# A change to a kernel

A Trainium2 kernel in raw Bass. Each change is traced through the code before it is run; then its result is given, and at the end why.

## The inputs

From the reference program:

~~~python
kernel_name = 'mk_recurrent_d1_jaxref_r4_9e49bf'
~~~

The reference program's inputs, by name, type and shape:

~~~text
L0_attn_hidden_states: float32 [4, 512, 512]
L0_attn_slope_rate: float32 [16, 1, 1]
L0_attn_w_qkv: float32 [6144, 512]
L0_attn_w_gate: float32 [2048, 512]
L0_attn_w_out: float32 [512, 2048]
L0_attn_norm_w: float32 [2048]
L0_ffn_router_weight: float32 [64, 512]
L0_ffn_router_bias: float32 [64]
L0_ffn_expert_bias: float32 [64, 512]
~~~

## The kernel

This version passes the check below. Parts that the changes do not touch are left out, as marked.

~~~python
from contextlib import ExitStack
import concourse.bass as bass
from concourse import mybir
F32 = mybir.dt.float32
F32R = mybir.dt.float32r
ALU = mybir.AluOpType
ACT = mybir.ActivationFunctionType
AX = mybir.AxisListType
NB = 4
T = 512
H = 512
NH = 16
HD = 128
NE = 64
C = 128
NPAIR = NH // 2
CYC = 2 * NPAIR
SLOTS = 28
# ... lines 19 to 22 left out
NXT = 4
X11, X21, X22, XT1, XT2, XT3, XT4 = range(7)
A11, A12, AS1, AS2, AS3, AS4, A22 = range(7)
PROD = {1: (A11, X11), 2: (A12, X21), 3: (AS4, X22), 4: (A22, XT4), 5: (AS1, XT1), 6: (AS2, XT2), 7: (AS3, XT3)}
GV, GQ0, GG, GQ1 = range(4)
def build(nc, x, wp, nw, slope, rw, rb, eb, out):
    with ExitStack() as ctx:
        def sb(name, shape, dt=F32):
            return ctx.enter_context(nc.sbuf_tensor(name, shape, dt))
        def pb(name):
# ... lines 33 to 38 stand in the diff
        WL = sb("WL", [128, 2, 7 * 256], F32R)
        STG = sb("STG", [128, 3, 1024])
        ST = sb("ST", [128, 1024])
        OH = sb("OH", [128, 1024], F32R)
        OL = sb("OL", [128, 1024], F32R)
        Y = sb("Y", [128, 2, 4, H])
        Q = sb("Q", [128, 2, T])
        K = sb("K", [128, 2, T])
        G = sb("G", [128, 2, 2, T])
        VT = sb("VT", [128, 2, 2, T])
# ... lines 49 to 51 left out
        KV = sb("KV", [128, 3, C])
        SQ = sb("SQ", [128, T])
        GH = sb("GH", [128, 2, 2, T], F32R)
        GL = sb("GL", [128, 2, 2, T], F32R)
        SS = sb("SS", [128, 2, T])
        DQ = sb("DQ", [128, NH, DQW])
        XR = sb("XR", [128, NXT, H])
# ... lines 59 to 63 left out
        WT = sb("WT", [128, 2, T], F32R)
# ... lines 65 to 70 left out
        ident = sb("ident", [128, 128])
        ones = sb("ones", [128, 4])
        half_ = sb("half_", [128, 4])
        ik = sb("ik", [128, 1])
        NW = sb("NW", [128, NH])
# ... lines 76 to 81 left out
        rs = sb("rs", [128, 2, 4, 2])
        nb = sb("nb", [128, 4])
        sv = sb("sv", [128, 4])
        rr = sb("rr", [128, 2, 4])
        BA = pb("BA")
        BS = [pb("BS0"), pb("BS1")]
        BD = pb("BD")
        PS = pb("PS")
        PT = pb("PT")
        PO = pb("PO")
        PX = pb("PX")
        prog = {e: [] for e in ("pe", "act", "dve", "pool", "sp")}
        waited = {e: {} for e in prog}
        done = {e: sem(f"s_{e}") for e in ("pe", "act", "dve", "pool")}
        count = {s.name: 0 for s in done.values()}
        def dsem(name):
            s = sem(name)
# ... lines 99 to 104 stand in the diff
        s_nw = dsem("s_nw")
        s_rw = dsem("s_rw")
        s_rb = dsem("s_rb")
        s_eb = dsem("s_eb")
        s_out = [dsem(f"s_out{i}") for i in range(NXT)]
        def raw(e, f):
            prog[e].append(f)
        def op(e, f):
            s = done[e]
            count[s.name] += 1
            prog[e].append(lambda eng: f(eng).then_inc(s, 1))
            return s, count[s.name]
        def dma(s, f):
            count[s.name] += 16
            prog["sp"].append(lambda eng: f(eng).then_inc(s, 16))
            return s, count[s.name]
        def wait(e, *tokens):
            for t in tokens:
                if t and t[1] > waited[e].get(t[0].name, 0):
                    waited[e][t[0].name] = t[1]
                    prog[e].append(lambda eng, t=t: eng.wait_ge(t[0], t[1]))
        def f32(ap):
            return ap.bitcast(F32)
        def mm3(eng, o, ah, al, bh, bl_, first, last, skip=False):
            eng.matmul(o, ah, bh, start=first, stop=False, skip_group_check=skip)
            eng.matmul(o, ah, bl_, start=False, stop=False, skip_group_check=skip)
            return eng.matmul(o, al, bh, start=False, stop=last, skip_group_check=skip)
        zero = P[:, 1, :]
        ixq = P[:, 0, 0:DQW]
        tk = {}
# ... lines 135 to 140 left out
            def pe(e):
                for b in BS:
                    e.matmul(b[:, :], zero[:, 0:128], zero, start=True, stop=True)
                for _ in range(WARM):
                    i = e.matmul(PX[:, 0:128], zero[:, 0:128], zero[:, 0:128], start=True, stop=True)
                return i
# ... lines 147 to 198 left out
        xr_free = [None] * NXT
        xr_next = [0]
        def x_tile(b, t, *more):
            k = xr_next[0] % NXT
            xr_next[0] += 1
            wait("sp", xr_free[k], *more)
            return XR[:, k, :], dma(s_x[k], lambda e: e.dma_start(XR[:, k, :], x[b, t * 128:(t + 1) * 128, :])), k
        def x_stats(h, t, tiles):
            wait("dve", tk.get("rs"))
            for i, (ap, tok, k) in enumerate(tiles):
                wait("dve", tok)
                a = op("dve", lambda e, i=i, ap=ap: e.bn_stats(st6[:, i, :], ap))
            wait("dve", a)
            for i in range(2):
                a = op("dve", lambda e, i=i: e.bn_aggr(mv[:, h, t, i, :], st6[:, i, :]))
            wait("dve", a)
            a = op("dve", lambda e: e.tensor_scalar(ve[:, :], mv[:, h, t, :, 1], LN_EPS, None, ALU.add))
            wait("pool", a, tk["half"])
            tk["rs"] = tk["rs", h, t] = op("pool", lambda e: e.tensor_tensor(
                rs[:, h, t, :], ve[:, :], half_[:, 0:2], ALU.pow))
# ... lines 219 to 221 left out
        def x_norm(h, t, tiles):
            (a0, tok0, _), (a1, tok1, _) = tiles
            wait("dve", tk["rs", h, t], tok0)
            a = op("dve", lambda e: e.scalar_tensor_tensor(nb[:, t:t + 1], mv[:, h, t, 1, 0:1], -1.0,
                                                           rs[:, h, t, 1:2], ALU.mult, ALU.mult))
            n0 = normed(h, t, 0, a0, a0)
            wait("act", a, tok1, tk["rs", h, t])
            n1 = op("act", lambda e: e.activation(a1, a1, ACT.Identity, bias=nb[:, t:t + 1],
                                                  scale=rs[:, h, t, 1:2]))
            tk["xn", h, t] = (n0, n1)
        def x_turn(h, t, tiles, banks, low="dve"):
            turned = []
            wait("pe", tk["ident"])
            for i, (ap, tok, k) in enumerate(tiles):
                bank, free = banks[i]
                wait("pe", tk["xn", h, t][i], *[f for f in free if f])
                def pe(e, ap=ap, bank=bank):
                    for kt in range(4):
                        s = slice(kt * 128, (kt + 1) * 128)
                        m = e.transpose(bank[:, s], ap[:, s], ident[:, :])
                    return m
# ... lines 243 to 248 left out
            tt = (K[:, :, :] if second else VT[:, 0, :, :]).rearrange("p a (k n) -> p (a k) n", k=4)
            at_ = VT[:, 1, t % 2, :].rearrange("p (k n) -> p k n", k=4)
            wait("act", turned[0], tk.get("x_old"), tk.get(("at", t % 2)), tk.get("vt_old"))
            ca = op("act", lambda e: e.activation(at_, a, ACT.Copy))
            ha = op("act", lambda e: e.activation(XH[:, 0:4, s], a, ACT.Copy))
            wait("dve", turned[1], ca, tk.get(("tt", second)), tk.get("vt_old"))
# ... lines 255 to 260 left out
            t4 = op("dve", lambda e: e.tensor_tensor(tt[:, 6:8, :], a[:, 2:4, :], tt[:, 2:4, :], ALU.subtract))
            t3 = op("dve", lambda e: e.tensor_tensor(tt[:, 4:6, :], tt[:, 2:4, :], at_[:, 0:2, :], ALU.subtract))
            la = op("dve", lambda e: e.tensor_tensor(XL[:, 0:4, s], a, f32(XH[:, 0:4, s]), ALU.subtract))
            wait("dve", hb)
            lb = op("dve", lambda e: e.tensor_tensor(XL[:, 4:6, s], b[:, 2:4, :], f32(XH[:, 4:6, s]), ALU.subtract))
            wait("act", t3)
            ht = op("act", lambda e: e.activation(XH[:, 6:14, s], tt, ACT.Copy))
            wait(low, ht)
            lt = op(low, lambda e: e.tensor_tensor(XL[:, 6:14, s], tt, f32(XH[:, 6:14, s]), ALU.subtract))
            tk["at", t % 2] = t3
# ... lines 271 to 281 stand in the diff
            src = STG[:, n % 3, :]
            a11, a12, a21, a22 = (src[:, i * 256:(i + 1) * 256] for i in range(4))
            s1, s2, s3, s4 = (ST[:, i * 256:(i + 1) * 256] for i in range(4))
            wait("pool", tk["stg", n], tk.get("st_h"), tk.get("st_l"))
            a = op("pool", lambda e: e.tensor_tensor(s1, a21, a22, ALU.add))
            op("pool", lambda e: e.tensor_tensor(s3, a11, a21, ALU.subtract))
            wait("pool", a)
            a = op("pool", lambda e: e.tensor_tensor(s2, s1, a11, ALU.subtract))
# ... lines 290 to 292 left out
        W_PARTS = [(0, 2, "stg", 0, 2), (2, 5, "s3", 0, 3), (5, 6, "s4", 3, 4), (6, 7, "stg", 3, 4)]
        def w_parts(g, which):
# ... lines 295 to 297 left out
            for i in which:
                b0, b1, of, s0, s1 = W_PARTS[i]
                dst = slice(b0 * 256, b1 * 256)
                src = (STG[:, n % 3, :] if of == "stg" else ST)[:, s0 * 256:s1 * 256]
                old = [tk.get(("prod", g - 2, q)) for q, (wb, _) in PROD.items() if b0 <= wb < b1]
                wait("act", tk["stg", n] if of == "stg" else tk[of, g], *old)
                a = op("act", lambda e, dst=dst, src=src: e.activation(WH[:, u, dst], src, ACT.Copy))
                if of != "stg":
                    tk["st_h"] = a
                wait("pool", a)
                a = op("pool", lambda e, dst=dst, src=src: e.tensor_tensor(
                    WL[:, u, dst], src, f32(WH[:, u, dst]), ALU.subtract))
                if of != "stg":
                    tk["st_l"] = a
                for b in range(b0, b1):
                    tk["w", g, b] = a
                if i == 3:
# ... lines 315 to 337 stand in the diff
            u = g % 2
            wb, xb = PROD[q]
            chain = BS[g % 2]
# ... lines 341 to 348 stand in the diff
                wait("pe", *tk.get("bd_free", ()))
            elif q in (6, 2):
                wait("pe", tk["seed", g])
            elif q == 7:
                wait("pe", tk["u2", g])
            elif q == 3:
                wait("pe", tk["c22", g])
            elif q == 4:
                wait("pe", tk["u3", g])
            def pe(e):
                for kt in range(2):
                    w = slice(wb * 256 + kt * 128, wb * 256 + (kt + 1) * 128)
                    i = mm3(e, bank[:, :], WH[:, u, w], WL[:, u, w], XH[:, 2 * xb + kt, :], XL[:, 2 * xb + kt, :],
# ... lines 362 to 367 stand in the diff
            elif q == 6:
                later.append((keep_u2, (g, chain, d)))
            elif q == 2:
                tk["ba_free"] = evict(g, 0, 0, BA, d)
            elif q == 7:
                dst = place(g, 1, 1)
                wait("act", d, *place_free(g, 1, 1))
                tk["u3", g] = a = op("act", lambda e: e.activation(dst, chain[:, :], ACT.Copy))
                wait("dve", a, tk["prod", g, 5])
                tk["c22", g] = op("dve", lambda e: e.tensor_tensor(dst, dst, BD[:, :], ALU.add))
                later.append((evict, (g, 1, 1, None, tk["c22", g])))
            elif q == 3:
                dst = place(g, 0, 1)
                wait("dve", d, tk["u2", g])
                a = op("dve", lambda e: e.tensor_tensor(dst, dst, BD[:, :], ALU.add))
                tk["bd_free"] = (a,)
                evict(g, 0, 1, None, a)
            elif q == 4:
                tk["bs_free", g % 2] = evict(g, 1, 0, chain, d)
        def keep_u2(g, chain, d):
# ... lines 388 to 409 stand in the diff
            wait("act", tok)
            if bank is not None:
                wait("act", *[t for t in place_free(g, o, b) if t])
            a = op("act", lambda e: e.activation(dst, src, func))
            if k == GV:
                tk["vt", c, o, b] = a
            elif k == GG:
# ... lines 417 to 420 left out
        def chunk(k):
            return slice(k * C, (k + 1) * C)
        def v_turn(c, r, b):
            wait("pe", tk["vt", c, r, b], tk["ident"], *tk.get("px", ()))
            def pe(e):
                for t in range(4):
                    m = e.transpose(PX[:, chunk(t)], VT[:, r, b, chunk(t)], ident[:, :])
                return m
            d = op("pe", pe)
            tk["vt_read", r, b] = d
            wait("act", d, tk.get(("v_read", b)))
            a = op("act", lambda e: e.activation(V[:, b, :, :], PX[:, :].rearrange("p (t n) -> p t n", t=4), ACT.Copy))
            tk["v", c, r, b] = a
# ... lines 434 to 446 stand in the diff
                DQ[:, h, 0:C].unsqueeze(1).to_broadcast([128, 4, C]), ALU.mult))
# ... lines 448 to 460 stand in the diff
            h = 2 * (c % NPAIR) + r
            wait("pe", tk["kd"], tk["v", c, r, b])
            def pe(e):
                for i in range(3):
                    m = e.matmul(PT[:, chunk(i)], KD[:, chunk(i)], V[:, b, i, :], start=True, stop=True)
                return m
            tk["state"] = s = op("pe", pe)
            past = DQ[:, h, 2 * C - 1:2 * C]
            wait("dve", s, tk.get("inter"), tk["dq", h // 4])
            a = op("dve", lambda e: e.tensor_copy(KV[:, 0, :], PT[:, chunk(0)]))
            for i in (1, 2):
                wait("dve", a)
                a = op("dve", lambda e, i=i: e.scalar_tensor_tensor(KV[:, i, :], KV[:, i - 1, :], past,
                                                                    PT[:, chunk(i)], ALU.mult, ALU.add))
            tk["kv"] = a
# ... lines 476 to 485 stand in the diff
            tk["q_read", b] = (d,)
            wait("dve", d)
            o = PO[:, C:4 * C].rearrange("p (k m) -> p k m", k=3)
            tk["scaled"] = op("dve", lambda e: e.tensor_tensor(
                o, o, DQ[:, h, C:2 * C].unsqueeze(1).to_broadcast([128, 3, C]), ALU.mult))
        def intra(c, r, b):
            wait("pe", tk["scaled"], tk["p", b], tk["v", c, r, b])
            def pe(e):
                for k in range(4):
                    m = e.matmul(PO[:, chunk(k)], V[:, b, k, :], P[:, b, chunk(k)], start=False, stop=True,
                                 skip_group_check=True)
                return m
# ... lines 498 to 516 stand in the diff
                a = op("pool", lambda e: e.tensor_copy(SS[:, b, :], SQ[:, :]))
            else:
# ... lines 519 to 543 stand in the diff
            wait("dve", a)
# ... lines 545 to 552 stand in the diff
            def pe(e):
                for n, (kt, i) in enumerate(terms):
                    w = RX[:, kt, :, :].rearrange("p k e -> p (k e)")
                    e.matmul(PX[:, :], w, XH[:, i, :], start=(n == 0), stop=False)
                    m = e.matmul(PX[:, :], w, XL[:, i, :], start=False, stop=(n == len(terms) - 1))
                return m
            d = op("pe", pe)
            wait("act", d, tk["rb"], tk.get("lg_read"), tk["router"])
            tk["lg"] = op("act", lambda e: e.activation(LG[:, :], PX[:, :], ACT.Identity, bias=RB[:, 0:1]))
            tk["px"] = (tk["lg"],)
        def ffn_exp(b):
            wait("pe", tk["lg"], *tk.get("px", ()))
            def pe(e):
                for t in range(4):
                    m = e.transpose(PX[:, t * 128:(t + 1) * 128], LG[:, t * 128:(t + 1) * 128], ident[:, :])
                return m
            d = op("pe", pe)
            src = PX[:, :].rearrange("p (t k e) -> p t k e", t=4, k=2)
            wait("dve", d)
            dve_chain(lambda e: e.tensor_copy(SC[:, :, :], src[:, :, 0, :]))
            tk["px"] = (dve_chain(lambda e: e.tensor_tensor(SC[:, :, :], SC[:, :, :], src[:, :, 1, :], ALU.add)),)
# ... lines 574 to 578 left out
        def ffn_scores(b):
# ... lines 580 to 590 left out
        def ffn_weights(b):
            wait("dve", tk["l"], tk.get(("sw_read", b)))
# ... lines 593 to 597 left out
        def ffn_turn(b):
            wait("pe", tk["wx"], *tk.get("px", ()))
            def pe(e):
                for t in range(4):
                    s = slice(t * 128, (t + 1) * 128)
                    m = e.transpose(PX[:, s], LG[:, s], ident[:, :])
                return m
            d = op("pe", pe)
            tk["lg_read"] = d
            wait("act", d, tk.get(("wt_read", b)))
# ... lines 608 to 631 stand in the diff
                e.matmul(PX[:, :], w, EH[:, :], start=True, stop=False)
                return e.matmul(PX[:, :], w, EL[:, :], start=False, stop=True)
            d = op("pe", pe)
            tk["wt_read", b] = d
            wait("dve", d, n)
            a = op("dve", lambda e: e.scalar_tensor_tensor(dst, dst, sw[:, b, t:t + 1], PX[:, :], ALU.mult, ALU.add))
# ... lines 638 to 656 stand in the diff
        def inserts(s):
            for f, a in at.pop(s, ()):
                f(*a)
        later = []
        def flush():
            while later:
                f, a = later.pop(0)
# ... lines 664 to 700 stand in the diff
                    s = SLOTS * c + 7 * k
                    plan(s + 2, w_sums, g + 2)
                    plan(s + 3, w_parts, g + 2, (0,))
# ... lines 704 to 741 stand in the diff
                if t < 2:
                    tile_of[0, t] = [(spots[2 * t + i], dma(s_xs[2 * t + i], lambda e, t=t, i=i: e.dma_start(
                        spots[2 * t + i], x[i, t * 128:(t + 1) * 128, :])), None) for i in range(2)]
                else:
                    load_tiles(0, t)
                if t == 0:
                    tk["sl"] = dma(s_sl, lambda e: e.dma_start(SL[:, :], slope.partition_broadcast(128)))
                if t == 1:
                    w_load(0)
# ... lines 751 to 779 left out
        w_parts(1, (0, 1, 2, 3))
        tk["ba_free"], tk["bd_free"] = first_free[0][0], (first_free[0][1],)
        tk["px"], tk["po"] = (first_free[1][0],), (first_free[1][1],)
        tk["g_read", 0, 0] = tk["g_read", 0, 1] = tk["g_read", 1, 0] = tk["g_read", 1, 1] = tk["xa", 0, 3]
        for g in range(4 * CYC):
# ... lines 785 to 794 stand in the diff
                if i == 4:
                    flush()
# ... lines 797 to 827 stand in the diff
        with nc.Block() as block:
            @block.tensor
            def _(eng):
                for f in prog["pe"]:
                    f(eng)
            @block.scalar
            def _(eng):
# ... lines 835 to 837 left out
            def _(eng):
# ... lines 839 to 841 left out
            def _(eng):
# ... lines 843 to 845 left out
            def _(eng):
                for f in prog["sp"]:
                    f(eng)
def layout(a):
    import numpy as np
    def tiles(w):
        return w.T.reshape(4, 128, w.shape[0]).transpose(1, 0, 2).reshape(128, -1)
    rb = np.asarray(a["L0_ffn_router_bias"])
    qkv, gate, wo = (np.asarray(a[f"L0_attn_w_{n}"]) for n in ("qkv", "gate", "out"))
    heads = qkv.reshape(NH, 3, HD, H)
    wp = np.empty((NPAIR, 5, 128, 1024), qkv.dtype)
    for p in range(NPAIR):
        h0, h1 = 2 * p, 2 * p + 1
        wp[p, 0] = np.concatenate([tiles(heads[h0, 2]), tiles(heads[h1, 2])], 1)
        wp[p, 1] = np.concatenate([tiles(heads[h0, 0]), tiles(heads[h0, 1])], 1)
        wp[p, 2] = np.concatenate([tiles(gate[h * HD:(h + 1) * HD]) for h in (h0, h1)], 1)
        wp[p, 3] = np.concatenate([tiles(heads[h1, 0]), tiles(heads[h1, 1])], 1)
        wp[p, 4] = np.concatenate([wo[:, h * HD:(h + 1) * HD].T for h in (h0, h1)], 1)
# ... lines 864 to 872 left out
def kernel(**inputs):
# ... lines 874 to 878 left out
    for name, a in layout(inputs).items():
        arrays[f"in_{name}"] = a = np.ascontiguousarray(a)
        args.append(nc.dram_tensor(f"in_{name}", a.shape, mybir.dt.from_np(a.dtype), kind="ExternalInput").ap())
# ... lines 882 to 885 left out
~~~

## The check

Each version is built for the chip and then run in the instruction-level simulator with its race detector on. The run must end, and the outputs must be finite and agree with the reference within bounds. A version can fail by a data race, a semaphore race, a deadlock, NaN or inf, wrong values, a read of memory that it has not written, or a refusal by the build. The simulator fills memory that was never written with NaN and refuses most reads of bytes that still belong to an earlier tile.

## Change 1, to the kernel above

~~~diff
--- before.py
+++ after.py
@@ -33,6 +33,9 @@
             return ctx.enter_context(nc.psum_tensor(name, [128, 512], F32))
         def sem(name):
             return ctx.enter_context(nc.semaphore(name))
+        dxh = nc.dram_tensor("dxh", (128, 14, T), F32, kind="Internal").ap()
+        dxl = nc.dram_tensor("dxl", (128, 14, T), F32, kind="Internal").ap()
+        dgd = nc.dram_tensor("dgd", (NB, T, H), F32, kind="Internal").ap()
         XH = sb("XH", [128, 14, T], F32R)
         XL = sb("XL", [128, 14, T], F32R)
         WH = sb("WH", [128, 2, 7 * 256], F32R)
@@ -99,6 +102,13 @@
             count[s.name] = 0
             return s
         s_x = [dsem(f"s_x{i}") for i in range(NXT)]
+        s_xb = [dsem(f"s_xb{i}") for i in range(7)]
+        s_us = dsem("s_us")
+        s_gl = [dsem(f"s_gl{i}") for i in range(NXT)]
+        s_gs = [dsem(f"s_gs{i}") for i in range(NXT)]
+        s_tx = [dsem(f"s_tx{i}") for i in range(8)]
+        s_tg = [dsem(f"s_tg{i}") for i in range(8)]
+        s_to = [dsem(f"s_to{i}") for i in range(8)]
         s_xs = [dsem(f"s_xs{i}") for i in range(4)]
         s_stg = [dsem(f"s_stg{i}") for i in range(3)]
         s_sl = dsem("s_sl")
@@ -271,11 +281,15 @@
             tk["tt", second] = lt
             tk["xa", h, t], tk["xt", h, t] = lb, lt
             return la, lb
+        def kind(g):
+            c, k = divmod(g, 4)
+            return (GV, GQ0, GQ1, GG)[k] if c == CYC - 1 else k
         stg_free = [None, None, None]
         def w_load(n):
             c, k = divmod(n, 5)
             wait("sp", *(stg_free[n % 3] or ()))
-            tk["stg", n] = dma(s_stg[n % 3], lambda e: e.dma_start(STG[:, n % 3, :], wp[c % NPAIR, k]))
+            tk["stg", n] = dma(s_stg[n % 3], lambda e: e.dma_start(
+                STG[:, n % 3, :], wp[c % NPAIR, kind(4 * c + k) if k < 4 else k]))
         def w_sums(g):
             c, k = divmod(g, 4)
             n = 5 * c + k
@@ -315,23 +329,21 @@
                     stg_free[n % 3] = (a,)
                     if n + 3 < 5 * CYC:
                         w_load(n + 3)
-        def o_parts(c):
+        def o_parts(c, r):
             n = 5 * c + 4
-            p = c % NPAIR
+            h = 2 * (c % NPAIR) + r
+            s = slice(r * 512, (r + 1) * 512)
             wait("act", tk["stg", n], tk["nw"], tk.get(("y", c - 1, 0, 3)), tk.get(("y", c - 1, 1, 3)))
             wait("dve", tk["stg", n], tk["nw"])
-            for r in range(2):
-                s = slice(r * 512, (r + 1) * 512)
-                h = 2 * p + r
-                a = op("act", lambda e, s=s, h=h: e.activation(OH[:, s], STG[:, n % 3, s], ACT.Copy,
-                                                               scale=NW[:, h:h + 1]))
-                wait("dve", a)
-                a = op("dve", lambda e, s=s, h=h: e.scalar_tensor_tensor(
-                    OL[:, s], STG[:, n % 3, s], NW[:, h:h + 1], f32(OH[:, s]), ALU.mult, ALU.subtract))
+            a = op("act", lambda e: e.activation(OH[:, s], STG[:, n % 3, s], ACT.Copy, scale=NW[:, h:h + 1]))
+            wait("dve", a)
+            a = op("dve", lambda e: e.scalar_tensor_tensor(
+                OL[:, s], STG[:, n % 3, s], NW[:, h:h + 1], f32(OH[:, s]), ALU.mult, ALU.subtract))
             tk["o", c] = a
-            stg_free[n % 3] = (a,)
-            if n + 3 < 5 * CYC:
-                w_load(n + 3)
+            if r:
+                stg_free[n % 3] = (a,)
+                if n + 3 < 5 * CYC:
+                    w_load(n + 3)
         def product(g, q):
             c, k = divmod(g, 4)
             h = c // NPAIR
@@ -341,8 +353,11 @@
             bank = BA if q in (1, 2) else BD if q in (5, 3) else chain
             first = q in (1, 5)
             wait("pe", tk["w", g, wb])
-            for t in range(4):
-                wait("pe", tk["xa" if xb < 3 else "xt", h, t])
+            if h:
+                wait("pe", tk["xb", xb])
+            else:
+                for t in range(4):
+                    wait("pe", tk["xa" if xb < 3 else "xt", h, t])
             if q == 1:
                 wait("pe", tk.get("ba_free"))
             elif q == 5:
@@ -362,6 +377,8 @@
                             first and kt == 0, q in (2, 3, 4) and kt == 1, True)
                 return i
             tk["prod", g, q] = d = op("pe", pe)
+            if h == 0 and c == NPAIR - 1 and k == 3:
+                x_block(xb, d)
             if q == 1:
                 wait("act", d, tk.get(("bs_free", g % 2)))
                 tk["seed", g] = op("act", lambda e: e.activation(chain[:, :], BA[:, :], ACT.Copy))
@@ -388,22 +405,28 @@
             dst = place(g, 0, 1)
             wait("act", d, *place_free(g, 0, 1))
             tk["u2", g] = op("act", lambda e: e.activation(dst, chain[:, :], ACT.Copy))
+        def q_at(c, r, b):
+            return STG[:, 2, b * T:(b + 1) * T] if c == CYC - 1 and r else Q[:, b, :]
+        def k_at(c, r, b):
+            return ST[:, b * T:(b + 1) * T] if c == CYC - 1 and r else K[:, b, :]
         def place(g, o, b):
-            k = g % 4
+            k = kind(g)
             if k == GV:
                 return VT[:, o, b, :]
             if k == GG:
                 return G[:, o, b, :]
-            return (K if o else Q)[:, b, :]
+            return (k_at if o else q_at)(g // 4, int(k == GQ1), b)
         def place_free(g, o, b):
-            k = g % 4
+            k = kind(g)
             if k == GV:
                 return tk.get(("vt_read", o, b), ()), *tk.get("tt_read", ())
             if k == GG:
                 return (tk.get(("g_read", o, b), ()),)
+            if k == GQ1 and g // 4 == CYC - 1:
+                return (tk["st_h"], tk["st_l"]) if o else stg_free[2]
             return *tk.get(("k_read" if o else "q_read", b), ()), *tk.get("tt_read", ())
         def evict(g, o, b, bank, tok):
-            c, k = divmod(g, 4)
+            c, k = g // 4, kind(g)
             dst = place(g, o, b)
             func = ACT.Sigmoid if k == GG else ACT.Silu
             src = dst if bank is None else bank[:, :]
@@ -434,13 +457,15 @@
             tk["px"] = (a,)
         def scores(c, r, b):
             h = 2 * (c % NPAIR) + r
+            q, kk = q_at(c, r, b), k_at(c, r, b)
             wait("pe", tk["q", c, r, b], tk["k", c, r, b], *tk.get("ps", ()))
             def pe(e):
                 for k in range(4):
-                    m = e.matmul(PS[:, chunk(k)], K[:, b, chunk(k)], Q[:, b, chunk(k)], start=True, stop=True)
+                    m = e.matmul(PS[:, chunk(k)], kk[:, chunk(k)], q[:, chunk(k)], start=True, stop=True)
                 return m
             d = op("pe", pe)
             tk["score", b] = d
+            tk["k_read", b] = (d, tk.get(("turned", b)))
             wait("dve", d, tk["dq", h // 4], tk.get(("p_read", b)), tk["ixq"])
             tk["p", b] = op("dve", lambda e: e.tensor_tensor(
                 P[:, b, :].rearrange("p (k m) -> p k m", k=4), PS[:, :].rearrange("p (k m) -> p k m", k=4),
@@ -448,13 +473,15 @@
             tk["ps"] = (tk["p", b],)
         def k_turn(c, r, b):
             h = 2 * (c % NPAIR) + r
+            kk = k_at(c, r, b)
             wait("pe", tk["k", c, r, b], tk["ident"], *tk.get("pt", ()))
             def pe(e):
                 for i in range(3):
-                    m = e.transpose(PT[:, chunk(i)], K[:, b, chunk(i)], ident[:, :])
+                    m = e.transpose(PT[:, chunk(i)], kk[:, chunk(i)], ident[:, :])
                 return m
             d = op("pe", pe)
-            tk["k_read", b] = (d, tk["score", b])
+            tk["turned", b] = d
+            tk["k_read", b] = (d, tk.get(("score", b)))
             wait("act", d, tk["ke"], tk.get("state"))
             tk["kd"] = op("act", lambda e: e.activation(KD[:, :], PT[:, 0:3 * C], ACT.Copy, scale=KE[:, h:h + 1]))
         def states(c, r, b):
@@ -476,10 +503,11 @@
             tk["pt"] = (a,)
         def inter(c, r, b):
             h = 2 * (c % NPAIR) + r
+            q = q_at(c, r, b)
             wait("pe", tk["kv"], *tk.get("po", ()))
             def pe(e):
                 for k in (1, 2, 3):
-                    m = e.matmul(PO[:, chunk(k)], KV[:, k - 1, :], Q[:, b, chunk(k)], start=(k == 1), stop=False,
+                    m = e.matmul(PO[:, chunk(k)], KV[:, k - 1, :], q[:, chunk(k)], start=(k == 1), stop=False,
                                  skip_group_check=True)
                 return m
             tk["inter"] = d = op("pe", pe)
@@ -498,19 +526,14 @@
             tk["out", c, r, b] = d = op("pe", pe)
             tk["p_read", b] = d
             tk["v_read", b] = d
-        def gate(c, r, b):
-            d = tk["out", c, r, b]
-            wait("dve", d, tk["g", c, r, b])
-            gf = G[:, r, b, :]
-            a = op("dve", lambda e: e.tensor_tensor(gf, PO[:, :], gf, ALU.mult))
-            wait("act", a, tk.get("sq_read"))
+        def save(c, r, b):
+            wait("act", tk["out", c, r, b], tk["vt_read", r, b])
+            tk["kept", r, b] = op("act", lambda e: e.activation(VT[:, r, b, :], PO[:, :], ACT.Copy))
+            squares(c, r, b)
+        def squares(c, r, b):
+            wait("act", tk["out", c, r, b], tk.get("sq_read"))
             q = op("act", lambda e: e.activation(SQ[:, :], PO[:, :], ACT.Square))
             tk["po"] = (q,)
-            wait("dve", a, tk.get(("y", c - 1, b, 3)))
-            a = op("dve", lambda e: e.tensor_copy(GH[:, r, b, :], gf))
-            wait("dve", a)
-            tk["gl", r, b] = tk["g_read", r, b] = op("dve", lambda e: e.tensor_tensor(
-                GL[:, r, b, :], gf, f32(GH[:, r, b, :]), ALU.subtract))
             wait("pool", q)
             if c % NPAIR == 0 and r == 0:
                 wait("pool", tk.get(("rms", b)))
@@ -519,25 +542,41 @@
                 wait("pool", tk["ss", b])
                 a = op("pool", lambda e: e.tensor_tensor(SS[:, b, :], SS[:, b, :], SQ[:, :], ALU.add))
             tk["ss", b] = tk["sq_read"] = a
-        def ypart(c, b, t):
-            wait("pe", tk["gl", 0, b], tk["gl", 1, b], tk["o", c], *tk.get("px", ()))
+        def gate(c, r, b):
+            late = c == CYC - 1
+            gf = G[:, r, b, :]
+            o = VT[:, r, b, :] if late else PO[:, :]
+            wait("dve", tk["kept", r, b] if late else tk["out", c, r, b], tk["g", c, r, b])
+            a = op("dve", lambda e: e.tensor_tensor(gf, o, gf, ALU.mult))
+            wait("act", a)
+            if not late:
+                squares(c, r, b)
+            wait("act", tk.get(("y", c - 1, b, 3)))
+            a = op("act", lambda e: e.activation(GH[:, r, b, :], gf, ACT.Copy))
+            wait("dve", a)
+            tk["gl", r, b] = tk["g_read", r, b] = op("dve", lambda e: e.tensor_tensor(
+                GL[:, r, b, :], gf, f32(GH[:, r, b, :]), ALU.subtract))
+        def ypart(c, b, t, bank=None):
+            bank, free = bank or (PX, tk.get("px", ()))
+            wait("pe", tk["gl", 0, b], tk["gl", 1, b], tk["o", c], *free)
             def pe(e):
                 s = slice(t * 128, (t + 1) * 128)
                 for r in range(2):
                     o = slice(r * 512, (r + 1) * 512)
-                    i = mm3(e, PX[:, :], GH[:, r, b, s], GL[:, r, b, s], OH[:, o], OL[:, o], r == 0, r == 1)
+                    i = mm3(e, bank[:, :], GH[:, r, b, s], GL[:, r, b, s], OH[:, o], OL[:, o], r == 0, r == 1)
                 return i
             tk["y", c, b, t] = d = op("pe", pe)
             dst = Y[:, b, t, :]
             wait("dve", d)
             if c % NPAIR == 0:
                 wait("dve", tk.get(("y_read", b, t)))
-                a = op("dve", lambda e: e.tensor_copy(dst, PX[:, :]))
+                a = op("dve", lambda e: e.tensor_copy(dst, bank[:, :]))
             else:
                 wait("dve", tk["ya", b, t])
-                a = op("dve", lambda e: e.tensor_tensor(dst, dst, PX[:, :], ALU.add))
+                a = op("dve", lambda e: e.tensor_tensor(dst, dst, bank[:, :], ALU.add))
             tk["ya", b, t] = a
-            tk["px"] = (a,)
+            if bank is PX:
+                tk["px"] = (a,)
         L = LG[:, 0:4 * NE].rearrange("p (t e) -> p t e", t=4)
         def dve_chain(f):
             a = op("dve", f)
@@ -545,8 +584,11 @@
             return a
         def ffn_logits(h, b):
             wait("pe", tk["router"], *tk.get("px", ()))
-            for t in range(4):
-                wait("pe", tk["xa", h, t], tk["xt", h, t])
+            if h:
+                wait("pe", *[tk["xb", i] for i in range(7)])
+            else:
+                for t in range(4):
+                    wait("pe", tk["xa", h, t], tk["xt", h, t])
             terms = [(0, 0), (1, 1), (2, 2), (3, 3)] if b == 0 else [(0, 0), (0, 6), (1, 1), (1, 7), (2, 4), (3, 5)]
             if b:
                 terms = [(0, 0), (0, 6), (1, 1), (1, 7), (2, 4), (3, 5)]
@@ -608,24 +650,32 @@
             tk["wt", b] = op("act", lambda e: e.activation(WT[:, b, :], PX[:, :], ACT.Copy))
             tk["px"] = (tk["wt", b],)
         def rms(b):
-            wait("pe", tk["ss", b], *tk.get("px", ()))
+            tk["px"] = (rms_in(b, PX, tk.get("px", ())),)
+        def rms_in(b, bank, free=None):
+            wait("pe", tk["ss", b], *(tk["ps"] if free is None else free))
             def pe(e):
                 for t in range(4):
-                    m = e.matmul(PX[:, t * 4:(t + 1) * 4], SS[:, b, t * 128:(t + 1) * 128], ones[:, :],
+                    m = e.matmul(bank[:, t * 4:(t + 1) * 4], SS[:, b, t * 128:(t + 1) * 128], ones[:, :],
                                  start=True, stop=True)
                 return m
             d = op("pe", pe)
             tk["rms", b] = d
-            src = PX[:, 0:16].rearrange("p (t n) -> p t n", t=4)[:, :, 0]
+            src = bank[:, 0:16].rearrange("p (t n) -> p t n", t=4)[:, :, 0]
             wait("dve", d, tk.get("rr_made"))
             a = op("dve", lambda e: e.tensor_scalar(sv[:, :], src, 1.0 / (NH * HD), RMS_EPS, ALU.mult, ALU.add))
-            tk["px"] = (a,)
+            if free is None:
+                tk["ps"] = (a,)
             wait("pool", a, *[tk.get(("y_read", b, t)) for t in range(4)])
             tk["rr", b] = tk["rr_made"] = op("pool", lambda e: e.tensor_tensor(rr[:, b, :], sv[:, :], half_[:, :], ALU.pow))
-        def g_tile(h, b, t, tile, dst, *free):
-            ap, tok, k = tile
-            wait("dve", tok, *free)
+            return a
+        def g_make(h, b, t):
+            ap, tok, k = x_tile(2 * h + b, t)
+            kg = xr_next[0] % NXT
+            xr_next[0] += 1
+            dst = XR[:, kg, :]
+            wait("dve", tok, xr_free[kg], tk["rs", h, t])
             n = normed(h, t, b, dst, ap)
+            xr_free[k] = n
             wait("pe", tk["wt", b], *tk.get("px", ()))
             w = WT[:, b, t * 128:(t + 1) * 128]
             def pe(e):
@@ -638,19 +688,72 @@
             tk["px"] = (a,)
             tk["sw_read", b] = a
             wait("act", a)
-            return op("act", lambda e: e.activation(dst, dst, ACT.Silu)), n
-        def final(h, b, t, tile, dst, g, en="pool"):
-            ap, tok, k = tile
-            wait("dve", g, tk["rr", b], tk["ya", b, t])
-            a = op("dve", lambda e: e.scalar_tensor_tensor(dst, Y[:, b, t, :], rr[:, b, t:t + 1], dst,
+            a = op("act", lambda e: e.activation(dst, dst, ACT.Silu))
+            wait("sp", a)
+            xr_free[kg] = tk["gd", h, b, t] = dma(s_gs[kg], lambda e: e.dma_start(
+                dgd[2 * h + b, t * 128:(t + 1) * 128, :], dst))
+        def g_load(h, b, t, ap, s, *free):
+            wait("sp", tk["gd", h, b, t], *free)
+            return dma(s, lambda e: e.dma_start(ap, dgd[2 * h + b, t * 128:(t + 1) * 128, :]))
+        def final(h, b, t, xt, gt, s, en="pool"):
+            (xa, xtok), (ga, gtok) = xt, gt
+            wait("dve", gtok, tk["rr", b], tk["ya", b, t])
+            a = op("dve", lambda e: e.scalar_tensor_tensor(ga, Y[:, b, t, :], rr[:, b, t:t + 1], ga,
                                                            ALU.mult, ALU.mult))
             tk["y_read", b, t] = a
-            wait(en, a, tok)
-            a = op(en, lambda e: e.tensor_tensor(ap, ap, dst, ALU.add))
+            wait(en, a, xtok)
+            a = op(en, lambda e: e.tensor_tensor(xa, xa, ga, ALU.add))
             wait("sp", a)
-            o = dma(s_out[k], lambda e: e.dma_start(out[2 * h + b, t * 128:(t + 1) * 128, :], ap))
-            xr_free[k] = o
-            return a
+            return a, dma(s, lambda e: e.dma_start(out[2 * h + b, t * 128:(t + 1) * 128, :], xa))
+        U = XR[:, 2:4, :].rearrange("p a n -> p (a n)")[:, 0:7 * C].rearrange("p (k n) -> p k n", k=7)
+        UH = WT[:, :, :].rearrange("p a n -> p (a n)")[:, 0:7 * C].rearrange("p (k n) -> p k n", k=7)
+        def x_second(t):
+            assert xr_next[0] % NXT == 0
+            load_tiles(1, t)
+            xr_next[0] += 2
+            x_stats(1, t, tile_of[1, t])
+        def x_second_norm(t):
+            x_norm(1, t, tile_of[1, t])
+        def unit_turn(t, kk):
+            tiles = tile_of[1, t]
+            wait("pe", tk["ident"], *tk["xn", 1, t], *tk.get("px", ()))
+            def pe(e):
+                for i, (b, kt) in enumerate(((0, kk), (0, kk + 2), (1, kk + 2), (1, kk))):
+                    m = e.transpose(PX[:, chunk(i)], tiles[b][0][:, chunk(kt)], ident[:, :])
+                return m
+            d = op("pe", pe)
+            if kk:
+                for ap, tok, k in tiles:
+                    xr_free[k] = d
+            wait("act", d, xr_free[2], xr_free[3])
+            tk["ua"] = op("act", lambda e: e.activation(
+                U[:, 0:3, :], PX[:, 0:3 * C].rearrange("p (k n) -> p k n", k=3), ACT.Copy))
+        def unit_mix(t, kk):
+            def sub(o, x_, y_):
+                return op("dve", lambda e: e.tensor_tensor(U[:, o, :], x_, y_, ALU.subtract))
+            wait("dve", tk["ua"])
+            a = sub(XT1, PX[:, chunk(3)], U[:, X11, :])
+            tk["px"] = (a,)
+            wait("dve", a)
+            a = sub(XT2, U[:, X22, :], U[:, XT1, :])
+            wait("dve", a)
+            sub(XT3, U[:, XT2, :], U[:, X11, :])
+            a = sub(XT4, U[:, X21, :], U[:, XT2, :])
+            wait("act", a, tk.get("uh_free"), tk["wt_read", 0], tk["wt_read", 1])
+            tk["uh"] = op("act", lambda e: e.activation(UH, U, ACT.Copy))
+        def unit_low(t, kk):
+            wait("dve", tk["uh"])
+            a = op("dve", lambda e: e.tensor_tensor(U.bitcast(F32R), U, f32(UH), ALU.subtract))
+            s = slice(t * 128, (t + 1) * 128)
+            wait("sp", tk["uh"], a)
+            dma(s_us, lambda e: e.dma_start(dxh[:, kk::2, s], f32(UH)))
+            d = dma(s_us, lambda e: e.dma_start(dxl[:, kk::2, s], U))
+            xr_free[2] = xr_free[3] = tk["uh_free"] = tk["us"] = d
+        def x_block(i, free):
+            s = slice(2 * i, 2 * i + 2)
+            wait("sp", tk["us"], free)
+            dma(s_xb[i], lambda e: e.dma_start(f32(XH[:, s, :]), dxh[:, s, :]))
+            tk["xb", i] = dma(s_xb[i], lambda e: e.dma_start(f32(XL[:, s, :]), dxl[:, s, :]))
         at = {}
         def plan(s, f, *a):
             at.setdefault(s, []).append((f, a))
@@ -664,37 +767,33 @@
                 f(*a)
         def heads_of(c, base):
             for r, s in ((0, base + 7), (1, base + 21)):
-                for b, o in ((0, (7, 7, 9, 11, 13, 14)), (1, (10, 11, 12, 14, 16, 17 if r else 18))):
-                    for f, k in zip((scores, k_turn, states, inter, intra, gate), o):
+                for b, o in ((0, (7, 7, 8, 10, 12, 12)), (1, (11, 10, 12, 14, 16, 16))):
+                    for f, k in zip((k_turn, scores, states, inter, intra, gate), o):
                         plan(s + k, f, c, r, b)
-            for s, r, b in ((12, 0, 0), (16, 0, 1), (25, 1, 0), (27, 1, 1)):
+            for s, r, b in ((11, 0, 0), (13, 0, 1), (25, 1, 0), (27, 1, 1)):
                 plan(base + s, v_turn, c, r, b)
-            for b, ss in ((0, (36, 37, 38, 39)), (1, (41, 43, 50, 52))):
+            for b, ss in ((0, (36, 38, 40, 42)), (1, (44, 46, 48, 50))):
                 for t, s in enumerate(ss):
                     plan(base + s, ypart, c, b, t)
+        def last_heads(c, base):
+            for s, f, r, b in ((11, v_turn, 0, 0), (13, v_turn, 0, 1), (20, v_turn, 1, 0), (24, v_turn, 1, 1),
+                               (14, k_turn, 0, 0), (14, scores, 0, 0), (15, states, 0, 0), (17, inter, 0, 0),
+                               (19, intra, 0, 0), (19, save, 0, 0),
+                               (17, scores, 0, 1), (18, k_turn, 0, 1), (19, states, 0, 1), (21, inter, 0, 1),
+                               (23, intra, 0, 1), (23, save, 0, 1),
+                               (21, k_turn, 1, 0), (21, scores, 1, 0), (22, states, 1, 0), (25, inter, 1, 0),
+                               (26, intra, 1, 0), (26, save, 1, 0),
+                               (24, k_turn, 1, 1), (24, scores, 1, 1), (26, states, 1, 1), (28, inter, 1, 1),
+                               (30, intra, 1, 1), (30, save, 1, 1),
+                               (24, gate, 0, 0), (27, gate, 1, 0), (28, gate, 0, 1), (30, gate, 1, 1)):
+                plan(base + s, f, c, r, b)
         tile_of = {}
         def load_tiles(h, t):
             tile_of[h, t] = [x_tile(2 * h + i, t) for i in range(2)]
-        def half_stats(h, t):
-            load_tiles(h, t)
-            x_stats(h, t, tile_of[h, t])
-            for ap, tok, k in tile_of[h, t]:
-                xr_free[k] = tk["rs", h, t]
-        g_of = {}
-        def g_make(h, b, t):
-            tile, g = x_tile(2 * h + b, t), x_tile_free()
-            g_of[b, t] = (tile, g, *g_tile(h, b, t, tile, g[0], g[1]))
-        def x_tile_free():
-            k = xr_next[0] % NXT
-            xr_next[0] += 1
-            return XR[:, k, :], xr_free[k], k
-        def final_at(h, b, t):
-            tile, g, tok, _ = g_of[b, t]
-            a = final(h, b, t, tile, g[0], tok)
-            xr_free[g[2]] = a
         for c in range(CYC):
             b0 = SLOTS * c
-            plan(b0 + 25, o_parts, c)
+            plan(b0 + 23, o_parts, c, 0)
+            plan(b0 + 26, o_parts, c, 1)
             for k in range(4):
                 g = 4 * c + k
                 if g + 2 < 4 * CYC:
@@ -704,38 +803,45 @@
                     plan(s + 4, w_parts, g + 2, (1,))
                     plan(s + 7, w_parts, g + 2, (2, 3))
         for c in range(CYC):
-            heads_of(c, SLOTS * c)
+            (heads_of if c + 1 < CYC else last_heads)(c, SLOTS * c)
         for h in range(2):
             for b in range(2):
                 base = SLOTS * (NPAIR * h + 1 + b)
-                plan(base + 18, ffn_logits, h, b)
-                plan(base + 20, ffn_exp, b)
-                plan(base + 22, ffn_scores, b)
-                plan(base + 23, ffn_weights, b)
-                plan(base + 26, ffn_turn, b)
+                plan(base + 17, ffn_logits, h, b)
+                plan(base + 19, ffn_exp, b)
+                plan(base + 21, ffn_scores, b)
+                plan(base + 22, ffn_weights, b)
+                plan(base + 23, ffn_turn, b)
+                base = SLOTS * (NPAIR * h + 3 + b)
+                for t, s in enumerate((3, 9, 17, 23)):
+                    plan(base + s, g_make, h, b, t)
         plan(2, router_loads)
         plan(6, router_parts)
         for i, s in enumerate((0, 3, 6, 9)):
             plan(s, decays, i)
+        for t in range(4):
+            base = SLOTS * (5 + t // 2) + 14 * (t % 2)
+            plan(base - 5, x_second, t)
+            plan(base + 1, x_second_norm, t)
+            for kk in range(2):
+                plan(base + 1 + 4 * kk, unit_turn, t, kk)
+                plan(base + 2 + 4 * kk, unit_mix, t, kk)
+                plan(base + 3 + 4 * kk, unit_low, t, kk)
+        fin = {}
+        def final_load(b, t):
+            xt = x_tile(b, t)
+            k = xr_next[0] % NXT
+            xr_next[0] += 1
+            fin[b, t] = (*xt, XR[:, k, :], g_load(0, b, t, XR[:, k, :], s_gl[k], xr_free[k]), k)
+        def final_first(b, t):
+            xa, xtok, k, ga, gtok, kg = fin[b, t]
+            xr_free[kg], xr_free[k] = final(0, b, t, (xa, xtok), (ga, gtok), s_out[k])
         base = SLOTS * NPAIR
-        for t in range(4):
-            plan(base - 60 + 5 * t, half_stats, 1, t)
-        for t in range(2):
-            plan(base - 8 + t, load_tiles, 1, t)
-        plan(base + 12, rms, 0)
-        plan(base + 24, rms, 1)
-        for i, (b, t) in enumerate([(0, 0), (0, 1), (0, 2), (0, 3), (1, 0), (1, 1), (1, 2), (1, 3)]):
-            plan(base + 13 + 2 * i + 5 * (i > 3), g_make, 0, b, t)
-            plan(base + 14 + 2 * i + 5 * (i > 3), final_at, 0, b, t)
-        def turns(h, after):
-            for t in range(4):
-                if (h, t) not in tile_of or t >= 2:
-                    load_tiles(h, t)
-                x_norm(h, t, tile_of[h, t])
-                banks = [(BA, (tk.get("ba_free"),)), (BD, tk.get("bd_free", ()))]
-                la, lb = x_turn(h, t, tile_of[h, t], banks, "dve")
-                tk["ba_free"], tk["bd_free"] = la, (lb,)
-                after(t)
+        plan(base + 13, rms, 0)
+        plan(base + 15, rms, 1)
+        for i, (b, t) in enumerate((b, t) for b in range(2) for t in range(4)):
+            plan(base + 12 + 2 * i, final_load, b, t)
+            plan(base + 15 + 2 * i, final_first, b, t)
         def first_tiles():
             spots = [G[:, i // 2, i % 2, :] for i in range(4)]
             for t in range(4):
@@ -785,10 +891,10 @@
             c, k = divmod(g, 4)
             s = SLOTS * c + 7 * k
             h = c // NPAIR
-            if k == 0 and c % NPAIR == 0:
-                tk["tt_read"] = (tk["tt", 0], tk.get(("tt", 1)))
+            if g == 0:
+                tk["tt_read"] = (tk["tt", 0], tk["tt", 1])
                 product(g, 1)
-            last = (g + 1) % (4 * NPAIR) == 0
+            last = g + 1 == 4 * CYC
             for i, (n, q) in enumerate(((g, 6), (g, 5), (g, 2), (g, 7), (g + 1, 1), (g, 4), (g, 3))):
                 if n == g or not last:
                     product(n, q)
@@ -797,31 +903,44 @@
                 inserts(s + i)
                 if i == 0:
                     flush()
-            if last and g + 1 < 4 * CYC:
-                e0 = s + 7
-                tk["x_old"] = tk["prod", g, 3]
-                tk["vt_old"] = None
-                steps = [range(0, 3), range(3, 5), range(5, 8), range(8, 12)]
-                moved = set()
-                def after(t):
-                    for i in steps[t]:
-                        for f, a in list(at.get(e0 + i, ())):
-                            if a and a[0] == c and f in (scores, k_turn, states, inter, intra, gate, ypart):
-                                at[e0 + i].remove((f, a))
-                                f(*a)
-                turns(1, after)
-        s = SLOTS * CYC
-        for i in range(13):
-            inserts(s + i)
-        rms(0)
-        for i in range(13, 25):
-            inserts(s + i)
-        rms(1)
+        base = SLOTS * (CYC - 1)
+        c = CYC - 1
+        flush()
+        spots = [(XR[:, k, :], (xr_free[k],)) for k in range(NXT)]
+        spots += [(Q[:, i, :], tk["q_read", i]) for i in range(2)]
+        spots += [(K[:, i, :], tk["k_read", i]) for i in range(2)]
+        spots += [(STG[:, u, i * T:(i + 1) * T], stg_free[u]) for u in range(2) for i in range(2)]
+        ends = []
+        tails = {}
+        def tail_load(i, b, t, sx, sg):
+            (xa, xf), (ga, gf) = sx, sg
+            wait("sp", *xf)
+            xt = dma(s_tx[i], lambda e: e.dma_start(xa, x[2 + b, t * 128:(t + 1) * 128, :]))
+            tails[i] = (xa, xt), (ga, g_load(1, b, t, ga, s_tg[i], *gf))
+        order = [(b, t) for b in range(2) for t in range(4)]
+        for i in range(6):
+            tail_load(i, *order[i], spots[2 * i], spots[2 * i + 1])
+        inserts(base + 28)
+        banks = [(PX, tk["px"]), (BA, (tk["ba_free"],)), (BD, tk["bd_free"]), (BS[0], (tk["bs_free", 0],)),
+                 (BS[1], (tk["bs_free", 1],)), (PS, tk["ps"]), (PT, tk["pt"])]
+        for i in range(4):
+            if i == 1:
+                inserts(base + 30)
+            if i == 2:
+                rms_in(0, PS)
+            ypart(c, *order[i], banks[i])
+        for i in range(4):
+            a, o = final(1, *order[i], *tails[i], s_to[i])
+            ends.append(o)
+            if i < 2:
+                tail_load(6 + i, *order[6 + i], (tails[i][0][0], (o,)), (tails[i][1][0], (a,)))
+        rms_in(1, PS)
+        for i in range(4, 8):
+            ypart(c, *order[i], (banks[4], banks[6], banks[1], banks[2])[i - 4] if i < 6 else
+                  ((BA, (tk["ya", 0, 1],)), (BD, (tk["ya", 0, 2],)))[i - 6])
+            ends.append(final(1, *order[i], *tails[i], s_to[i])[1])
         assert not at, at.keys()
-        for b in (0, 1):
-            for t in range(4):
-                g_make(1, b, t)
-                final_at(1, b, t)
+        wait("sp", *ends)
         for i in range(NXT):
             if count[s_out[i].name]:
                 wait("sp", (s_out[i], count[s_out[i].name]))
~~~

### Trace

1. The hunks in order.
 - Three Internal DRAM tensors are added: `dxh`, `dxl`, `dgd`.
 - New DMA semaphores are added: `s_xb`, `s_us`, `s_gl`, `s_gs`, `s_tx`, `s_tg`, `s_to`.
 - `kind(g)` swaps the gate and second QK groups in cycle 15; `w_load` follows it.
 - `o_parts` is split by r (OH, OL).
 - `product` waits on `xb` for h=1 and calls `x_block`.
 - `q_at`/`k_at` put the last head's Q in STG slot 2 and its K in ST.
 - `scores`, `k_turn` and `inter` use these.
 - `gate` is split into `save`, `squares` and `gate` (PO, SQ, VT, GH).
 - `ypart` gains a bank argument (default PX); `rms_in` likewise.
 - `g_make` stores to `dgd`; `final` takes tiles.
 - `x_second`, `unit_turn`, `unit_mix`, `unit_low` and `x_block` make the second half's X through PX, XR slots 2 and 3, WT and DRAM.
 - The planning tables, the loop's end and the tail are rewritten.

2. DMA semaphores. `unit_low` issues two DMAs on `s_us`, 32 per call. Could a partial count satisfy a wait? The next pair follows `tk["uh"]`, which follows the activation that waited for `xr_free[2]`, the full earlier count. So 32, 64, … are each reached before more increments are issued. `s_xb[i]` gets two DMAs and is waited on at 32. Both close.

3. XH overwrite. `x_block(xb, d)` runs for g=31. Each q names a different X block in PROD, so product (31,q) is that block's last first-half reader, and SP waits for d. Product (32,1) is emitted in iteration g=31, after the X11 block from (31,1) in iteration 30, so `tk["xb", 0]` exists. The last `unit_low` is at step 182+7=189, before step 210, so `tk["us"]` is final. Closed.

4. Arithmetic of the units. `unit_mix` gives XT1 = X12−X11, XT2 = X22−XT1, XT3 = XT2−X11, XT4 = X21−XT2. The last two match `t3` and `t4` of `x_turn`. `dxh[:, kk::2, s]` has seven rows of 128, the shape of UH. Operands are legal: DMAs touch only SBUF and DRAM, and PX is read by ScalarE and VectorE.

5. WT reuse. UH lies over WT, and `unit_mix` waits for `wt_read` of both batches. The second-half `ffn_turn` rewrites WT after a PE chain that waited for every `xb`, which follows `us`. Ordered.

6. Last cycle storage. STG slot 2 last holds n=77 (77 % 3 = 2), the group g=62 itself; `stg_free[2]` is set by w_parts(62, 3) at step 427, before g=62's evictions. ST: w_parts(63,(2,3)) is emitted at step 434, and the first eviction into ST is at i=3 (437), so `st_h` and `st_l` are the final ones. Closed.

7. PX ownership, the most shared bank. In the loop over g, each PX user takes `tk["px"]` as its free token and must publish a new one before another user is emitted. `unit_turn` waits `*tk.get("px", ())`, writes four transposes into PX and emits `tk["ua"]`, an activation reading `PX[:, 0:3 * C]`. It does not assign `tk["px"]`. That assignment comes in `unit_mix`, after the subtract reading `PX[:, chunk(3)]`. These are planned at `base + 1 + 4 * kk` and `base + 2 + 4 * kk`. Can another PX user be emitted between them?

8. First trip, t=0, base=140: turns at 141 and 145, mixes at 142 and 146. In cycle 5 `v_turn` sits at 151, 153, 165 and 167. The yparts of cycle 4 sit at 112 + (36, 38, 40, 42, 44, 46, 48, 50) = 148, 150, 152, 154, 156, 158, 160, 162. None of these is 141 to 146. This trip is clean.

9. Middle trip, t=1, base=28·5+14=154: turns at 155 and 159, mixes at 156 and 160. ypart(4,1,0) is at 156 and ypart(4,1,2) at 160, the same steps as the mixes. Which runs first? `plan` appends, and `inserts` runs the list in order. `heads_of` plans its yparts in the loop over CYC, before the `for t in range(4)` block that plans the units. So step 156 emits ypart(4,1,0) first and `unit_mix(1,0)` second.

10. At that point `tk["px"]` still holds the token of ypart(4,0,3) at 154, already waited for by PE in `unit_turn`. The ypart waits for `gl` of b=1, `tk["o", 4]` and that old token. Those come from cycle 4 work, before `ua` on ACT. Does an intervening PE wait supply order? Step 155 is g=22, i=1; step 156 begins with product(22, 2), which waits for `tk["seed", 22]`, an ACT instruction emitted at g=21, i=4, before `ua`. ACT's semaphore value for it is below that of `ua`. Nothing on PE waits for `ua`.

11. Consequence: PE's ypart matmuls write all of PX, `start=True` first, while ACT may still be reading PX chunks 0 to 2 for `ua`. The Trainium skill's PSUM page says that a TensorE write and a ScalarE access in the same bank and quadrant at once raise a collision, and its rule is to semaphore-guard PSUM by bank × quadrant. Order on the PE queue gives ACT no protection.

12. The VectorE subtract is emitted after ypart's add, which waited for the matmuls. Its `PX[:, chunk(3)]` therefore holds attention output instead of X12, so XT1 through XT4 of that unit would also be wrong. t=3, base=182, repeats the clash at steps 184 and 188 with the yparts of cycle 5 (140+44 and 140+48).

13. Remaining places, briefly. XR: `g_make` and the finals take two slots each, and each slot is released by its own reader or store. Tail banks: the i=6 and i=7 yparts reuse BA and BD behind `ya[0,1]` and `ya[0,2]`, their correct last readers. The six pairs of `spots` carry free tokens. No further fault shows.

14. Weighing. The unguarded PX window is fixed by the plan tables, not by timing luck: ACT's `ua` read and PE's ypart write have no wait between them at steps 156, 160, 184 and 188. The wrong XT values follow from the same hole but would show only at the output comparison. The race detector should object first, on PX between the unit's copy and the ypart matmul.

Verdict before the run: it fails with a data race (chance of passing: 4 in 100).

### Result

The version failed with a data race.

~~~text
PsumBankConflict: PSUM bank conflict (core 0): Activation READ(PX) and the earlier PE WRITE(PX) both use PSUM bank 7, partitions 0-31, and nothing orders them: the earlier instruction is PE instruction #1722 and engine Activation is only synchronized with PE instructions through #1710.
Prior Instruction I-2066 :  PE Matmult out=[dt.float32@PX_set:[[512, 128], [1, 512]]] in=[dt.float32r@OH_set+512:[[1024, 128], [1, 512]], dt.float32r@GL_set+1536:[[2048, 128], [1, 128]]] start_tensor_calc=False stop_tensor_calc=True tile_size=(128, 128) tile_position=(0, 0)  update:S[s_pe]++1
Current Instruction I-6703 : ACT Activation wait:S[s_us]>=64 out=[dt.float32@XR_set+1024:[[2048, 128], [1, 384]]] in=[dt.float32@PX_set:[[512, 128], [1, 384]], 0, 1, 0] func=ActivationFunctionType.Copy  update:S[s_act]++1
~~~

## Trying a fix

Step 9 found it. ACT's copy, waiting for `s_us` 64, is unit (1,0). PE's #1722 is the last matmul of ypart(4,1,0), whose PX write ACT has not waited for. The chunk 3 subtract also needs PX, so the repair must emit `unit_mix` before any ypart.

~~~diff
--- before.py
+++ after.py
@@ -826,5 +826,5 @@
             for kk in range(2):
                 plan(base + 1 + 4 * kk, unit_turn, t, kk)
-                plan(base + 2 + 4 * kk, unit_mix, t, kk)
+                plan(base + 1 + 4 * kk, unit_mix, t, kk)
                 plan(base + 3 + 4 * kk, unit_low, t, kk)
         fin = {}
~~~

`unit_mix` now follows `unit_turn` directly at 155, 159, 183 and 187, so the yparts at 156, 160, 184 and 188 wait for the subtract, which itself waited for `ua`. `wt_read` exists since step 135, and `unit_low` stays two steps later, before the next turn. No wait names a later instruction, so no deadlock is added. The rewritten tail and the DRAM round trips, which the first fault may have hidden, are the remaining risk. Chance of passing: 80 in 100.

The patched version passed the check.

The pass confirms that the subtract closes the hole; the patched version was not run on a chip. It cures the fault, giving up the step between turn and mix: VectorE and ScalarE take up the mix one step earlier. "`wt_read` exists since step 135" is wrong: batch 1's token exists from 115, and 135 sets its last first-half value. "must emit" binds only while the subtract reads PX. No other printed place needs mending.

## Why change 1 failed

The deciding rule is the code's own: whoever takes PX through `tk["px"]` has to publish a token that covers its last read before another PX user is emitted. Before the change every printed user that took PX through `tk["px"]` did so in the function that took the bank, as `v_turn` still does. The second half's X went through `turns`, which gave `x_turn` the banks BA and BD and published their tokens after each call; the calls for the first half are in left-out lines. On a chip the subtract would also read attention output behind ypart's add, so harm is expected (not run).

The trace in hindsight. The trace's forecast was right. Steps 7, 9 and 10 decided it: the token published late, the tie at step 156, and no PE wait for `ua`. The recount agrees: 154+1=155, 154+2=156, 112+44=156, and for t=3, 182+2=184 and 140+44=184.

The result confirms the first clash only. The clashes at 160, 184 and 188 are not run in the failing version. Step 12's wrong XT values, a second effect of the same hole, are not run either; the patched version lacks it because its subtract reads PX before the ypart is emitted, and the ypart then waits for that subtract. The pass is consistent with the closures in steps 2 to 6 and 13, in the simulator only.

To carry over. When a new stage shares a PSUM bank through a free token, check that a token covering the stage's last read is published before another user of the bank is emitted. Where taking and publishing are planned apart, list every other user planned between them, including ties within one step and their insertion order.
